# A change to a kernel

A Trainium2 kernel in raw Bass. Each change is traced through the code before it is run; then its result is given, and at the end why.

## The inputs

From the reference program:

~~~python
kernel_name = 'mk_sandwich_d1_jaxref_r8_332a55'
_drawn_inputs = setup_inputs
def setup_inputs(seed: int=0):
    np.random.seed(seed)
    _w = jnp.asarray
    def _L0_attn_setup():
        import jax, jax.numpy as jnp
        import numpy as np
        B, L, H, N2 = (8, 256, 128, 32)
        def s4_kernel(log_dt, C_re, C_im, log_A_re, A_im, L):
            dt = jnp.exp(log_dt)
            C = C_re + 1j * C_im
            A = -jnp.exp(log_A_re) + 1j * A_im
            dtA = A * dt[:, None]
            Ck = C * (jnp.exp(dtA) - 1.0) / A
            K = jnp.exp(dtA[:, :, None] * jnp.arange(L, dtype=jnp.float32))
            return 2.0 * jnp.einsum('hn,hnl->hl', Ck, K).real
        key = jax.random.key(seed)
        ks = jax.random.split(key, 8)
        return {'x': jax.random.normal(ks[0], (B, L, H), dtype=jnp.float32), 'log_dt': jax.random.uniform(ks[1], (H,), dtype=jnp.float32) * (np.log(0.1) - np.log(0.001)) + np.log(0.001), 'C_re': jax.random.normal(ks[2], (H, N2), dtype=jnp.float32), 'C_im': jax.random.normal(ks[3], (H, N2), dtype=jnp.float32), 'log_A_re': jax.random.normal(ks[4], (H, N2), dtype=jnp.float32), 'A_im': jnp.ones((H, N2), dtype=jnp.float32), 'D': jax.random.normal(ks[5], (H,), dtype=jnp.float32), 'W': jax.random.normal(ks[6], (2 * H, H), dtype=jnp.float32) * (1.0 / np.sqrt(H)), 'b': jax.random.normal(ks[7], (2 * H,), dtype=jnp.float32) * 0.01}
    _L0_attn_in = _L0_attn_setup()
    def _L0_ffn_setup():
        import jax, jax.numpy as jnp
        import numpy as np
        DIM = 128
        HIDDEN = 384
        SCALE = 1.0 / 127.0
        def _dequant(w_int, dtype):
            return w_int.astype(dtype) * jnp.asarray(SCALE, dtype)
        key = jax.random.key(seed)
        k_x, k_g, k_u, k_d = jax.random.split(key, 4)
        x = jax.random.normal(k_x, (4, 256, DIM), dtype=jnp.float32)
        w_gate = jax.random.randint(k_g, (HIDDEN, DIM), -127, 128, dtype=jnp.int32)
        w_up = jax.random.randint(k_u, (HIDDEN, DIM), -127, 128, dtype=jnp.int32)
        w_down = jax.random.randint(k_d, (DIM, HIDDEN), -127, 128, dtype=jnp.int32)
        return {'x': x, 'w_gate': w_gate, 'w_up': w_up, 'w_down': w_down}
    _L0_ffn_in = _L0_ffn_setup()
    _d = {'L0_attn_x': _L0_attn_in['x'], 'L0_attn_log_dt': _L0_attn_in['log_dt'], 'L0_attn_C_re': _L0_attn_in['C_re'], 'L0_attn_C_im': _L0_attn_in['C_im'], 'L0_attn_log_A_re': _L0_attn_in['log_A_re'], 'L0_attn_A_im': _L0_attn_in['A_im'], 'L0_attn_D': _L0_attn_in['D'], 'L0_attn_W': _L0_attn_in['W'], 'L0_attn_b': _L0_attn_in['b'], 'L0_ffn_w_gate': _L0_ffn_in['w_gate'], 'L0_ffn_w_up': _L0_ffn_in['w_up'], 'L0_ffn_w_down': _L0_ffn_in['w_down']}
    _x0 = _d['L0_attn_x']
    _d['L0_attn_x'] = jax.random.normal(jax.random.fold_in(jax.random.key(seed), 1), (8, 512, 128), dtype=_x0.dtype)
    del _x0
    return _d
def setup_inputs(seed=0):
    import zlib
    import numpy as np
    out = dict(_drawn_inputs(seed))
    spreads = {'L0_attn_A_im': (1.0, 0.2)}
    factors = {'L0_attn_b': 8.0}
    for name, (base, spread) in spreads.items():
        noise = np.random.default_rng([zlib.crc32(name.encode()), seed]).standard_normal(out[name].shape)
        drawn = base * np.exp(spread * noise) if base else spread * noise
        out[name] = jnp.asarray(drawn.astype(out[name].dtype))
    for name, factor in factors.items():
        out[name] = (out[name] * factor).astype(out[name].dtype)
    return out
~~~

## The kernel

This version passes the check below. Parts that the changes do not touch are left out, as marked.

~~~python
from contextlib import ExitStack
import numpy as np
import concourse.bass as bass
from concourse import mybir
B, L, H, N2 = 8, 512, 128, 32
HID = 384
P = 128
M = L // 2
MT = M // P
F = L
FT = F // P
T = L // P
J = HID // P
HQ = H // 2
NR = 32
NA = L // NR
NA1 = NA + 1
PAIR = 2
EPS = 1e-5
SCALE = 1.0 / 127.0
ROUND = 1.5 * 2.0**23
TWO_PI = 6.283185
UNIT = T * H
# ... lines 24 to 27 left out
ALU = mybir.AluOpType
ACT = mybir.ActivationFunctionType
def shape_constants():
# ... lines 31 to 41 left out
    gen = np.concatenate([np.tile(powers, (P, 1)), np.where(is_re, 0.25, 0.0), *signs, np.full((P, 1), np.pi / 2)], axis=1)
    out = {"fwd": fwd, "inv": inv, "rot": rot, "gen": gen, "ident": np.eye(P), "parts3": np.eye(3)}
    return {k: np.ascontiguousarray(v, dtype=np.float32) for k, v in out.items()}
def build(nc, d):
    es = ExitStack()
    with es:
        def sb(name, shape, dt=F32):
            return es.enter_context(nc.sbuf_tensor(name, shape, dt))
        def sem(name):
            return es.enter_context(nc.semaphore(name))
        x_tok = sb("x_tok", [P, B, T, H])
        u_tok = sb("u_tok", [P, B, T, H])
        fold = sb("fold", [P, 2, MT, B, H])
# ... lines 55 to 59 left out
        gen = sb("gen", [P, NA1 + NR + 5])
# ... lines 61 to 71 left out
        eps_t = sb("eps_t", [P, PAIR * T])
        zero_t = sb("zero_t", [P, PAIR * T])
        held = sb("held", [P, 1])
        small = sb("small", [P, 19, HQ])
# ... lines 76 to 87 left out
        GA, GB = HQ * NA1, HQ * NR
        pool_a = sb("pool_a", [P, 2 * GA + 2 * GA + GA])
        mag_a = pool_a[:, 0:GA].rearrange("p (h k) -> p h k", h=HQ)
        t_a = pool_a[:, GA:2 * GA]
# ... lines 92 to 99 left out
        mag_b, t_b, k_b = (pool_b[:, GB * k:GB * (k + 1)] for k in range(3))
# ... lines 101 to 114 left out
        bank = [es.enter_context(nc.psum_tensor(f"bank{i}", [P, 512], F32)) for i in range(8)]
        ssm_in, gen_in, fwd_in, inv_in, misc_in, ffn_in, setup_p, bias_step = (sem(n) for n in "ssm_in gen_in fwd_in inv_in misc_in ffn_in setup_p bias_step".split())
        bias_ready, w_half, ffn_w, ffn_wh, ffn_wl, g_exp, g_rate, g_arg_a = (sem(n) for n in "bias_ready w_half ffn_w ffn_wh ffn_wl g_exp g_rate g_arg_a".split())
        g_arg_b, g_mag_a, g_mag_b, g_ta, g_tb, g_tb_phase, g_ua, g_ka = (sem(n) for n in "g_arg_b g_mag_a g_mag_b g_ta g_tb g_tb_phase g_ua g_ka".split())
        g_fa, g_kb, g_fb, g_sin_a, g_sin_b, g_uv, g_sm, g_recip = (sem(n) for n in "g_fa g_kb g_fb g_sin_a g_sin_b g_uv g_sm g_recip".split())
        g_ck, g_b, g_pp, g_zero, k2_done, k2_out, kq_done, kq_out = (sem(n) for n in "g_ck g_b g_pp g_zero k2_done k2_out kq_done kq_out".split())
        kd_added, k_folded, kt_done, kt_out, kf_done, kr_turned, k_ready, ln1_bn = (sem(n) for n in "kd_added k_folded kt_done kt_out kf_done kr_turned k_ready ln1_bn".split())
        ln1_mv, ln1_step, ln1_rs, u_ready, fold_ready, fwd_done, fwd_out, terms = (sem(n) for n in "ln1_mv ln1_step ln1_rs u_ready fold_ready fwd_done fwd_out terms".split())
        re_done, terms_p, im_done, eo_done, odd_out, y_done, gelu_done, z_done = (sem(n) for n in "re_done terms_p im_done eo_done odd_out y_done gelu_done z_done".split())
        tanh_done, t_done, tu_done, bn2, mv2_s, step2, rs2, w2_done = (sem(n) for n in "tanh_done t_done tu_done bn2 mv2_s step2 rs2 w2_done".split())
        x1_done, bn3, mv3_s, step3, rs3_s, v_done, vt_done, vh_done = (sem(n) for n in "x1_done bn3 mv3_s step3 rs3_s v_done vt_done vh_done".split())
        vl_done, gu_done, silu_done, h_done, dn_done, bn4, mv4, step4 = (sem(n) for n in "vl_done gu_done silu_done h_done dn_done bn4 mv4 step4".split())
        rs4, w4_done, o_done, stored = (sem(n) for n in "rs4 w4_done o_done stored".split())
        x_in = [sem(f"x_in{j}") for j in range(B // PAIR)]
        pow_a, pow_b = gen[:, 0:NA1], gen[:, NA1:NA1 + NR]
        PH = NA1 + NR
        def rows(ap, n):
            return ap.unsqueeze(1).to_broadcast([P, n, ap.shape[1]])
        def cols(ap, n):
            return ap.unsqueeze(2).to_broadcast([P, ap.shape[1], n])
        def seq(ap, b):
            return ap[:, bass.ds(b, 1), :, :].rearrange("p a t h -> p (a t) h")
        def tile_of(ap, b, t):
            return ap[:, bass.ds(b, 1), t, :].rearrange("p a h -> p (a h)")
        def spectrum(c, b):
            return spec[:, c, :, bass.ds(b, 1), :].rearrange("p f a h -> p (f a) h")
        def fwd_bank(j, ft):
            return ft if j < 2 else 4 + ft
        def past(i, n):
            return not isinstance(i, int) or i >= n
        def unit_steps(eng, lo, hi, step):
            with eng.Fori(lo // 2, hi // 2) as k:
                step(2 * k, 0)
                step(2 * k + 1, 1)
        block = es.enter_context(nc.Block())
        @block.sync
        def _(sp):
            sp.dma_start(ssm[:], d["ssm"].rearrange("p (k h) -> p k h", k=5)).then_inc(ssm_in, 16)
            sp.dma_start(gen[:], d["gen"]).then_inc(gen_in, 16)
            xd = d["x"].rearrange("b (t p) h -> p b t h", p=P)
            def load_x(j):
                for b in range(PAIR * j, PAIR * j + PAIR):
                    sp.dma_start(x_tok[:, b], xd[:, b]).then_inc(x_in[j], 16)
            load_x(0)
            sp.dma_start(fwd[:], d["fwd"].rearrange("p (c t f) -> p c t f", c=2, t=MT)).then_inc(fwd_in, 16)
            load_x(1)
            sp.dma_start(bias3[:], d["b"]).then_inc(misc_in, 16)
            sp.dma_start(parts3[:], d["parts3"]).then_inc(misc_in, 16)
            sp.dma_start(ident[:], d["ident"]).then_inc(misc_in, 16)
            sp.dma_start(rot[:], d["rot"].rearrange("p (c t) -> p c t", c=3)).then_inc(misc_in, 16)
            sp.dma_start(d_col[:], d["d"]).then_inc(misc_in, 16)
            sp.dma_start(w_out[:], d["w"]).then_inc(misc_in, 16)
            load_x(2)
            sp.dma_start(w_int[:], d["ffn"]).then_inc(ffn_in, 16)
            load_x(3)
            sp.dma_start(inv[:], d["inv"].rearrange("p (c t m) -> p c t m", c=2, t=FT)).then_inc(inv_in, 16)
            od = d["out"].rearrange("b (t p) h -> p b t h", p=P)
            with sp.Fori(0, B) as i:
                sp.wait_ge(o_done, i + 1)
                sp.dma_start(od[:, bass.ds(i, 1)], x_tok[:, bass.ds(i, 1)]).then_inc(stored, 16)
            sp.wait_ge(stored, 16 * B)
        @block.gpsimd
        def _(pool):
            tt = nc.gpsimd.tensor_tensor
            nc.gpsimd.memset(half_neg[:], -0.5).then_inc(setup_p, 1)
            nc.gpsimd.memset(eps_t[:], EPS).then_inc(setup_p, 1)
            nc.gpsimd.memset(zero_t[:], 0.0).then_inc(setup_p, 1)
            nc.gpsimd.memset(ones3[:], 1.0).then_inc(setup_p, 1)
            nc.gpsimd.memset(p_mat, 0.0).then_inc(g_zero, 1)
            def rstd(n, mean_var, rs_, nb_, step, done):
                k = rs_.shape[1]
                tt(rs_, mean_var[:, :, 1], eps_t[:, 0:k], ALU.add).then_inc(step, 1)
                pool.wait_ge(step, 3 * n + 1)
                tt(rs_, rs_, half_neg[:, 0:k], ALU.pow).then_inc(step, 1)
                pool.wait_ge(step, 3 * n + 2)
                tt(nb_, mean_var[:, :, 0], rs_, ALU.mult).then_inc(step, 1)
                pool.wait_ge(step, 3 * n + 3)
                tt(nb_, zero_t[:, 0:k], nb_, ALU.subtract).then_inc(done, 1)
            def ln1_rstd(j):
                pool.wait_ge(ln1_mv, j + 1)
                if j >= 2:
                    pool.wait_ge(u_ready, j - 1)
                rstd(j, mv[:, j % 2], rs[:, j % 2], nb[:, j % 2], ln1_step, ln1_rs)
            def ln1_fold(j):
                pool.wait_ge(u_ready, j + 1)
                for mt in range(MT):
                    for c, op in ((0, ALU.add), (1, ALU.subtract)):
                        last = tt(fold[:, c, mt, bass.ds(PAIR * j, PAIR), :], u_tok[:, bass.ds(PAIR * j, PAIR), MT + mt, :],
                                  u_tok[:, bass.ds(PAIR * j, PAIR), mt, :], op)
                last.then_inc(fold_ready, 1)
            sm = [small[:, k] for k in range(19)]
            g_, w_, cr, ci = sm[0], ssm[:, 1], ssm[:, 2], ssm[:, 3]
            count = [0]
            def s_op(out, a, b, op):
                count[0] += 1
                tt(out, a, b, op).then_inc(g_sm, 1)
            def s_wait():
                pool.wait_ge(g_sm, count[0])
            pool.wait_ge(gen_in, 16)
            pool.wait_ge(g_rate, 2)
            tt(mag_b.rearrange("p (h r) -> p h r", h=HQ), cols(sm[2], NR), rows(pow_b, HQ), ALU.mult).then_inc(g_arg_b, 1)
            s_op(sm[6], g_, g_, ALU.mult)
            s_op(sm[7], w_, w_, ALU.mult)
            s_op(sm[8], cr, g_, ALU.mult)
            s_op(sm[9], ci, w_, ALU.mult)
            s_op(sm[10], cr, w_, ALU.mult)
            s_op(sm[11], ci, g_, ALU.mult)
            s_wait()
            s_op(sm[12], sm[6], sm[7], ALU.add)
            s_op(sm[14], sm[9], sm[8], ALU.subtract)
            s_op(sm[15], sm[10], sm[11], ALU.add)
            s_wait()
            pool.wait_ge(g_recip, 1)
            s_op(sm[14], sm[14], sm[13], ALU.mult)
            s_op(sm[15], sm[15], sm[13], ALU.mult)
            ln1_rstd(0)
            pool.wait_ge(g_mag_a, 1)
            pool.wait_ge(g_sin_a, 2)
            er = mag_a[:, :, NA]
            sin_a = k_a.rearrange("p v (h k) -> p v h k", h=HQ)
            s_op(sm[4], er, sin_a[:, 1, :, NA], ALU.mult)
            s_op(sm[5], er, sin_a[:, 0, :, NA], ALU.mult)
            s_wait()
            nc.gpsimd.tensor_scalar(sm[4], sm[4], -1.0, None, ALU.add).then_inc(g_sm, 1)
            count[0] += 1
            s_wait()
# ... lines 241 to 244 left out
            s_wait()
            tt(sm[16], sm[6], sm[7], ALU.add).then_inc(g_ck, 1)
            tt(sm[17], sm[8], sm[9], ALU.subtract).then_inc(g_ck, 1)
            ln1_fold(0)
            pool.wait_ge(g_mag_b, 1)
            pool.wait_ge(g_sin_b, 1)
            tt(b_mat, mag_b.rearrange("p (h r) -> p h r", h=HQ), k_b.rearrange("p (h r) -> p h r", h=HQ), ALU.mult).then_inc(g_b, 1)
            ln1_rstd(1)
            ln1_rstd(2)
            pool.wait_ge(ffn_w, 1)
            pool.wait_ge(ffn_wh, 1)
            tt(wl[:], w_ffn[:, 0:2 * HID], wh[:].bitcast(F32), ALU.subtract).then_inc(ffn_wl, 1)
            ln1_fold(1)
            ln1_fold(2)
            ln1_rstd(3)
            def product(i, s):
                pool.wait_ge(k_ready, 2)
                if past(i, 2):
                    pool.wait_ge(eo_done, i - 1)
                else:
                    pool.wait_ge(fwd_out, FT)
                if past(i, 1):
                    pool.wait_ge(im_done, i)
                tt(term_p[:, 0], spectrum(0, i), kspec[:, 1], ALU.mult).then_inc(terms_p, 1)
                tt(term_p[:, 1], spectrum(1, i), kspec[:, 0], ALU.mult).then_inc(terms_p, 1)
                pool.wait_ge(terms_p, 2 * i + 2)
                tt(yspec[:, s, 1], term_p[:, 0], term_p[:, 1], ALU.add).then_inc(im_done, 1)
            def rstd2(i, s):
                pool.wait_ge(mv2_s, i + 1)
                rstd(i, mv[:, s, 0:T], rs[:, s, 0:T], nb[:, s, 0:T], step2, rs2)
            def rstd3(i, s):
                pool.wait_ge(mv3_s, i + 1)
                rstd(i, mv3[:, s], rs3[:, s], nb3[:, s], step3, rs3_s)
            def rstd4(i, s):
                pool.wait_ge(mv4, i + 1)
                rstd(i, mv[:, s, 0:T], rs[:, s, 0:T], nb[:, s, 0:T], step4, rs4)
            product(0, 0)
            product(1, 1)
            ln1_fold(3)
            pool.wait_ge(fwd_out, 2 * FT)
            product(2, 0)
            def step(i, s):
                rstd2(i - 2, s)
                product(i + 2, s)
            product(3, 1)
            pool.wait_ge(fwd_out, FT * (B // PAIR))
            pool.wait_ge(u_ready, B // PAIR)
            unit_steps(pool, 2, B - 2, step)
            rstd2(B - 4, 0)
# ... lines 294 to 298 left out
            def ffn_step(i, s):
                rstd3(i + 2, s)
                rstd4(i - 1, 1 - s)
# ... lines 302 to 308 left out
        def _(act):
            a = nc.scalar.activation
            act.wait_ge(ssm_in, 16)
            a(small[:, 0], ssm[:, 0], ACT.Exp).then_inc(g_exp, 1)
            a(small[:, 1], ssm[:, 4], ACT.Exp).then_inc(g_exp, 1)
            act.wait_ge(g_arg_a, 1)
            a(mag_a, mag_a, ACT.Exp).then_inc(g_mag_a, 1)
            act.wait_ge(gen_in, 16)
            act.wait_ge(g_tb, 1)
            a(t_b, t_b, ACT.Identity, bias=gen[:, PH:PH + 1]).then_inc(g_tb_phase, 1)
            act.wait_ge(g_arg_b, 1)
            a(mag_b, mag_b, ACT.Exp).then_inc(g_mag_b, 1)
            def normalise(src, dst, rs_, nb_, done):
                n = rs_.shape[1]
                for t in range(n):
                    last = a(dst(t), src(t), ACT.Identity, scale=rs_[:, t:t + 1], bias=nb_[:, t:t + 1])
                last.then_inc(done, 1)
            def ln1_norm(j):
                act.wait_ge(ln1_rs, j + 1)
                normalise(lambda n: tile_of(x_tok, PAIR * j + n // T, n % T), lambda n: tile_of(u_tok, PAIR * j + n // T, n % T),
                          rs[:, j % 2], nb[:, j % 2], u_ready)
            def evacuate(j):
                for ft in range(FT):
                    act.wait_ge(fwd_done, FT * j + ft + 1)
                    a(spec[:, :, ft, PAIR * j:PAIR * j + PAIR, :], bank[fwd_bank(j, ft)][:].rearrange("p (c b h) -> p c b h", c=2, b=PAIR),
                      ACT.Copy).then_inc(fwd_out, 1)
            act.wait_ge(g_fa, 2)
            a(k_a[:, 0], k_a[:, 0], ACT.Sin, scale=TWO_PI).then_inc(g_sin_a, 1)
            a(k_a[:, 1], k_a[:, 1], ACT.Sin, scale=-TWO_PI, bias=gen[:, PH + 4:PH + 5]).then_inc(g_sin_a, 1)
            ln1_norm(0)
            act.wait_ge(g_fb, 1)
            a(k_b, k_b, ACT.Sin, scale=TWO_PI).then_inc(g_sin_b, 1)
            act.wait_ge(misc_in, 96)
            a(w_out[:, 0:H], w_out[:, 0:H], ACT.Copy, scale=0.5).then_inc(w_half, 1)
            act.wait_ge(ffn_in, 16)
            a(w_ffn[:], w_int[:], ACT.Copy, scale=SCALE).then_inc(ffn_w, 1)
            act.wait_ge(ffn_w, 1)
            a(wh[:], w_ffn[:, 0:2 * HID], ACT.Copy).then_inc(ffn_wh, 1)
            evacuate(0)
            for n in range(2):
                act.wait_ge(k2_done, n + 1)
                a(k2s[:, 16 * n:16 * n + 16, :], bank[4 + n][0:2 * NA, :].rearrange("p (h r) -> p h r", h=16),
                  ACT.Copy).then_inc(k2_out, 1)
            ln1_norm(1)
            ln1_norm(2)
            act.wait_ge(kt_done, 1)
            a(kfold_t.rearrange("p c t h -> p (c t h)"), bank[6][:], ACT.Copy).then_inc(kt_out, 1)
            evacuate(1)
            ln1_norm(3)
            def odd_copy(i, s):
                act.wait_ge(eo_done, i + 1)
                if past(i, 2):
                    act.wait_ge(y_done, i - 1)
                a(odd[:, s], bank[s][:, M:2 * M], ACT.Copy).then_inc(odd_out, 1)
            def gelu(i, s):
                act.wait_ge(y_done, i + 1)
                if past(i, 2):
                    act.wait_ge(z_done, i - 1)
                a(yact[:, s], ypre[:, s], ACT.Gelu).then_inc(gelu_done, 1)
            def tanh(i, s):
                act.wait_ge(z_done, i + 1)
                if past(i, 2):
                    act.wait_ge(t_done, i - 1)
                for k in range(2):
                    g = bank[2 + 2 * s + k][:].rearrange("p (t o) -> p t o", t=2)[:, :, H:2 * H]
                    last = a(th[:, s, 2 * k:2 * k + 2, :], g, ACT.Tanh, scale=0.5)
                last.then_inc(tanh_done, 1)
            def norm2(i, s):
                act.wait_ge(rs2, i + 1)
                normalise(lambda t: tbuf[:, s, t], lambda t: tbuf[:, s, t], rs[:, s, 0:T], nb[:, s, 0:T], w2_done)
            def norm3(i, s):
                act.wait_ge(rs3_s, i + 1)
                if past(i, 2):
                    act.wait_ge(vt_done, i - 1)
                normalise(lambda t: tile_of(x_tok, i, t), lambda t: vbuf[:, s, t], rs3[:, s], nb3[:, s], v_done)
            def norm4(i, s):
                act.wait_ge(rs4, i + 1)
                if past(i, 2):
                    act.wait_ge(o_done, i - 1)
                normalise(lambda t: bank[4 + s][:, H * t:H * t + H], lambda t: tbuf[:, s, t], rs[:, s, 0:T], nb[:, s, 0:T], w4_done)
            def v_high(i, s):
                act.wait_ge(vt_done, i + 1)
                if past(i, 2):
                    act.wait_ge(gu_done, J * i - J)
                a(vh[:, s], bank[6 + s][:], ACT.Copy).then_inc(vh_done, 1)
            def silu(i, s, j):
                n = J * i + j
                r = (J * s + j) % 2
                act.wait_ge(gu_done, n + 1)
                if past(n, 2):
                    act.wait_ge(h_done, n - 1)
                a(sg[:, r], bank[2 * r][:], ACT.Silu).then_inc(silu_done, 1)
            def step(i, s, older=True):
                odd_copy(i, s)
                gelu(i, s)
                tanh(i - 1, 1 - s)
                if older:
                    norm2(i - 2, s)
            odd_copy(0, 0)
            gelu(0, 0)
            evacuate(2)
            step(1, 1, older=False)
            evacuate(3)
            unit_steps(act, 2, B - 2, step)
            step(B - 2, 0)
            norm3(0, 0)
# ... lines 415 to 421 left out
            def ffn_step(i, s, prev=True, more=2):
                if prev:
                    silu(i, s, 0)
                if more >= 1:
                    v_high(i + 1, 1 - s)
                silu(i, s, 1)
                if more >= 2:
                    norm3(i + 2, s)
                silu(i, s, 2)
                if prev:
                    norm4(i - 1, 1 - s)
# ... lines 433 to 439 left out
        def _(dve):
            tt, ts, stt = nc.vector.tensor_tensor, nc.vector.tensor_scalar, nc.vector.scalar_tensor_tensor
            def moments(n, src, st_, mv_, bn, done):
                k = st_.shape[1]
                for t in range(k):
                    nc.vector.bn_stats(st_[:, t, :], src(t)).then_inc(bn, 1)
                dve.wait_ge(bn, n + k)
                nc.vector.memset(held[:], 0.0)
                for t in range(k):
                    last = nc.vector.bn_aggr(mv_[:, t, :], st_[:, t, :])
                last.then_inc(done, 1)
            def ln1_moments(j):
                dve.wait_ge(x_in[j], 16 * PAIR)
                if j >= 2:
                    dve.wait_ge(ln1_rs, j - 1)
                moments(PAIR * T * j, lambda n: tile_of(x_tok, PAIR * j + n // T, n % T), st[:, j % 2], mv[:, j % 2], ln1_bn, ln1_mv)
            dve.wait_ge(g_exp, 2)
            stt(small[:, 2], small[:, 0], -1.0, small[:, 1], ALU.mult, ALU.mult).then_inc(g_rate, 1)
            stt(small[:, 3], ssm[:, 1], float(1 / (2 * np.pi)), small[:, 1], ALU.mult, ALU.mult).then_inc(g_rate, 1)
            dve.wait_ge(g_rate, 2)
            dve.wait_ge(gen_in, 16)
            tt(mag_a, cols(small[:, 2, :], NA1), rows(pow_a, HQ), ALU.mult).then_inc(g_arg_a, 1)
            tt(t_b.rearrange("p (h r) -> p h r", h=HQ), cols(small[:, 3, :], NR), rows(pow_b, HQ), ALU.mult).then_inc(g_tb, 1)
            ln1_moments(0)
            dve.wait_ge(g_sm, 7)
            nc.vector.reciprocal(small[:, 13], small[:, 12]).then_inc(g_recip, 1)
            tt(t_a.rearrange("p (h k) -> p h k", h=HQ), cols(small[:, 3, :], NA1), rows(pow_a, HQ), ALU.mult).then_inc(g_ta, 1)
            dve.wait_ge(g_ta, 1)
            ts(k_a[:, 1], t_a, ROUND, -ROUND, ALU.add, ALU.add).then_inc(g_ka, 1)
            dve.wait_ge(g_ka, 1)
            tt(k_a[:, 0], t_a, k_a[:, 1], ALU.subtract).then_inc(g_fa, 1)
            dve.wait_ge(g_fa, 1)
            stt(k_a[:, 1], k_a[:, 0], -1.0, k_a[:, 0], ALU.mult, ALU.max).then_inc(g_fa, 1)
            dve.wait_ge(g_tb_phase, 1)
            ts(k_b, t_b, ROUND, -ROUND, ALU.add, ALU.add).then_inc(g_kb, 1)
            dve.wait_ge(g_kb, 1)
            tt(k_b, t_b, k_b, ALU.subtract).then_inc(g_fb, 1)
            dve.wait_ge(g_mag_a, 1)
            dve.wait_ge(g_sin_a, 2)
            sin_a = k_a.rearrange("p v (h k) -> p v h k", h=HQ)
            for v in range(2):
                tt(sin_a[:, v, :, 0:NA], mag_a[:, :, 0:NA], sin_a[:, v, :, 0:NA], ALU.mult).then_inc(g_uv, 1)
            dve.wait_ge(g_ck, 2)
            ts(small[:, 8], small[:, 16], gen[:, PH + 1:PH + 2], None, ALU.mult).then_inc(g_uv, 1)
            ts(small[:, 9], small[:, 16], gen[:, PH + 3:PH + 4], None, ALU.mult).then_inc(g_uv, 1)
            dve.wait_ge(g_uv, 4)
            stt(small[:, 10], small[:, 17], gen[:, PH + 3:PH + 4], small[:, 8], ALU.mult, ALU.add).then_inc(g_uv, 1)
            stt(small[:, 11], small[:, 17], gen[:, PH + 2:PH + 3], small[:, 9], ALU.mult, ALU.add).then_inc(g_uv, 1)
            dve.wait_ge(g_uv, 6)
            for v, c in ((1, 10), (0, 11)):
                tt(sin_a[:, v, :, 0:NA], sin_a[:, v, :, 0:NA], cols(small[:, c, :], NA), ALU.mult).then_inc(g_uv, 1)
            dve.wait_ge(g_uv, 8)
            dve.wait_ge(g_zero, 1)
            for q in range(2):
                pp = slice(64 * q, 64 * q + 64)
                tt(p_mat[pp, :, NA * q:NA * q + NA], sin_a[pp, 0, :, 0:NA], sin_a[pp, 1, :, 0:NA], ALU.add).then_inc(g_pp, 1)
            ln1_moments(1)
            ln1_moments(2)
            dve.wait_ge(misc_in, 96)
            bcount = [0]
            def b_op(ins):
                bcount[0] += 1
                ins.then_inc(bias_step, 1)
                dve.wait_ge(bias_step, bcount[0])
# ... lines 504 to 517 left out
            for n in range(2):
                dve.wait_ge(kq_done, n + 1)
                nc.vector.tensor_copy(kq[:, L * n:L * n + L], bank[4 + n][0:HQ, :]).then_inc(kq_out, 1)
            dve.wait_ge(kq_out, 2)
            kqv = kq.rearrange("p (r q a) -> p q a r", r=NR, q=2)
            tt(kq[:, 0:2 * NA:NA], kq[:, 0:2 * NA:NA], d_col[:], ALU.add).then_inc(kd_added, 1)
            dve.wait_ge(kd_added, 1)
            for q in range(2):
                high = kqv[:, q, NA // 2:NA, :]
                low = kqv[:, q, 0:NA // 2, :][:, ::-1, ::-1]
                for c, op in ((0, ALU.add), (1, ALU.subtract)):
                    tt(kfold[:, c, q].rearrange("p (a r) -> p a r", r=NR), high, low, op).then_inc(k_folded, 1)
            ln1_moments(3)
            dve.wait_ge(kf_done, 1)
            for c in range(2):
                tt(kspec[:, c], bank[4][:].rearrange("p (f h) -> p f h", f=FT), cols(rot[:, c], H), ALU.mult).then_inc(kr_turned, 1)
            dve.wait_ge(kf_done, 2)
            for c, k in ((0, 2), (1, 0)):
                dve.wait_ge(kr_turned, c + 1)
                for ft in range(FT):
                    last = stt(kspec[:, c, ft], bank[7][:, H * ft:H * ft + H], rot[:, k, ft:ft + 1], kspec[:, c, ft],
                               ALU.mult, ALU.add)
                last.then_inc(k_ready, 1)
            def product(i, s):
                if past(i, 2):
                    dve.wait_ge(eo_done, i - 1)
                else:
                    dve.wait_ge(fwd_out, FT)
                    dve.wait_ge(k_ready, 2)
                tt(term[:, s, 0], spectrum(0, i), kspec[:, 0], ALU.mult).then_inc(terms, 1)
                tt(term[:, s, 1], spectrum(1, i), kspec[:, 1], ALU.mult).then_inc(terms, 1)
                dve.wait_ge(terms, 2 * i + 2)
                tt(yspec[:, s, 0], term[:, s, 0], term[:, s, 1], ALU.subtract).then_inc(re_done, 1)
            def unfold(i, s):
                dve.wait_ge(odd_out, i + 1)
                if past(i, 2):
                    dve.wait_ge(gelu_done, i - 1)
                tt(ypre[:, s, M:L], bank[s][:, 0:M], odd[:, s], ALU.add)
                tt(ypre[:, s, 0:M], bank[s][:, 0:M], odd[:, s], ALU.subtract).then_inc(y_done, 1)
            def gated(i, s):
                dve.wait_ge(tanh_done, i + 1)
                if past(i, 2):
                    dve.wait_ge(x1_done, i - 1)
                for k in range(2):
                    a_ = bank[2 + 2 * s + k][:].rearrange("p (t o) -> p t o", t=2)[:, :, 0:H]
                    last = stt(tbuf[:, s, 2 * k:2 * k + 2, :], th[:, s, 2 * k:2 * k + 2, :], 1.0, a_, ALU.add, ALU.mult)
                last.then_inc(t_done, 1)
            def add_u(i, s):
                dve.wait_ge(t_done, i + 1)
                tt(tbuf[:, s], tbuf[:, s], seq(u_tok, i), ALU.add).then_inc(tu_done, 1)
            def moments2(i, s):
                dve.wait_ge(tu_done, i + 1)
                moments(T * i, lambda t: tbuf[:, s, t], st[:, s, 0:T], mv[:, s, 0:T], bn2, mv2_s)
            def add_x(i, s):
                dve.wait_ge(w2_done, i + 1)
                tt(seq(x_tok, i), seq(x_tok, i), tbuf[:, s], ALU.add).then_inc(x1_done, 1)
            def moments3(i, s):
                dve.wait_ge(x1_done, i + 1)
                moments(T * i, lambda t: tile_of(x_tok, i, t), st3[:, s], mv3[:, s], bn3, mv3_s)
            def v_low(i, s):
                dve.wait_ge(vh_done, i + 1)
                tt(vl[:, s], bank[6 + s][:], vh[:, s].bitcast(F32), ALU.subtract).then_inc(vl_done, 1)
            def hidden(i, s, j):
                n = J * i + j
                r = (J * s + j) % 2
                dve.wait_ge(silu_done, n + 1)
                if j == 0 and past(i, 2):
                    dve.wait_ge(dn_done, i - 1)
                tt(hb[:, s, j], sg[:, r], bank[2 * r + 1][:], ALU.mult).then_inc(h_done, 1)
            def moments4(i, s):
                dve.wait_ge(dn_done, i + 1)
                moments(T * i, lambda t: bank[4 + s][:, H * t:H * t + H], st[:, s, 0:T], mv[:, s, 0:T], bn4, mv4)
            def add_out(i, s):
                dve.wait_ge(w4_done, i + 1)
                tt(seq(x_tok, i), seq(x_tok, i), tbuf[:, s], ALU.add).then_inc(o_done, 1)
            def step(i, s, older=True, more=True):
                unfold(i, s)
                if more:
                    product(i + 2, s)
                gated(i - 1, 1 - s)
                add_u(i - 1, 1 - s)
                moments2(i - 1, 1 - s)
                if older:
                    add_x(i - 2, s)
            product(0, 0)
            product(1, 1)
            unfold(0, 0)
            dve.wait_ge(fwd_out, 2 * FT)
            product(2, 0)
            step(1, 1, older=False)
            dve.wait_ge(fwd_out, FT * (B // PAIR))
            unit_steps(dve, 2, B - 2, step)
            step(B - 2, 0, more=False)
# ... lines 611 to 642 left out
        def _(pe):
            mm = nc.tensor.matmul
            pe.wait_ge(fwd_in, 16)
            def forward(j, ft):
                if ft == 0:
                    pe.wait_ge(fold_ready, j + 1)
                if j == 1:
                    pe.wait_ge(fwd_out, ft + 1)
                if j == 2:
                    pe.wait_ge(k_ready, 2)
                    pe.wait_ge(kt_out, 1)
                if j == 3:
                    pe.wait_ge(fwd_out, 2 * FT + ft + 1)
                for c in range(2):
                    for mt in range(MT):
                        last = mm(bank[fwd_bank(j, ft)][:, PAIR * H * c:PAIR * H * (c + 1)], fwd[:, c, mt, P * ft:P * ft + P],
                                  fold[:, c, mt, PAIR * j:PAIR * j + PAIR, :].rearrange("p b h -> p (b h)"),
                                  start=(mt == 0), stop=(mt == MT - 1))
                last.then_inc(fwd_done, 1)
            for ft in range(FT):
                forward(0, ft)
            pe.wait_ge(g_b, 1)
            pe.wait_ge(g_pp, 2)
            for h in range(HQ):
                last = mm(bank[4 + h // 16][0:2 * NA, NR * (h % 16):NR * (h % 16) + NR], p_mat[:, h, :], b_mat[:, h, :],
                          start=True, stop=True)
# ... lines 669 to 672 left out
            for r in range(NR):
                last = nc.tensor.transpose(bank[4 + r // 16][0:HQ, 2 * NA * (r % 16):2 * NA * (r % 16) + 2 * NA],
                                           k2s[:, :, r], ident[0:2 * NA, 0:2 * NA])
                if r % 16 == 15:
                    last.then_inc(kq_done, 1)
            pe.wait_ge(k_folded, 4)
            for c in range(2):
                for mt in range(MT):
                    for q in range(2):
                        n = (c * MT + mt) * 2 + q
                        last = nc.tensor.transpose(bank[6][:, HQ * n:HQ * n + HQ], kfold[:, c, q, P * mt:P * mt + P],
                                                   ident[0:HQ, 0:HQ])
            last.then_inc(kt_done, 1)
            pe.wait_ge(kt_out, 1)
            for c in range(2):
                for ft in range(FT):
                    for mt in range(MT):
                        last = mm(bank[4 + 3 * c][:, H * ft:H * ft + H], fwd[:, c, mt, P * ft:P * ft + P], kfold_t[:, c, mt, :],
                                  start=(mt == 0), stop=(mt == MT - 1))
                last.then_inc(kf_done, 1)
            for ft in range(FT):
                forward(1, ft)
            def inverse(i, s):
                pe.wait_ge(re_done, i + 1)
                if past(i, 2):
                    pe.wait_ge(y_done, i - 1)
                else:
                    pe.wait_ge(fwd_out, FT + i + 1)
                for c in range(2):
                    if c == 1:
                        pe.wait_ge(im_done, i + 1)
                    for ft in range(FT):
                        last = mm(bank[s][:, M * c:M * c + M], yspec[:, s, c, ft, :], inv[:, c, ft, :],
                                  start=(ft == 0), stop=(ft == FT - 1))
                last.then_inc(eo_done, 1)
            def linear(i, s):
                pe.wait_ge(gelu_done, i + 1)
                if past(i, 2):
                    pe.wait_ge(t_done, i - 1)
                for t in range(T):
                    o = bank[2 + 2 * s + t // 2][:, 2 * H * (t % 2):2 * H * (t % 2) + 2 * H]
                    mm(o, ones3[:], bias_b[:, 2], start=True, stop=False)
                    last = mm(o, yact[:, s, P * t:P * t + P], w_out[:], start=False, stop=True)
                last.then_inc(z_done, 1)
            def turn_v(i, s):
                pe.wait_ge(v_done, i + 1)
                if past(i, 2):
                    pe.wait_ge(vl_done, i - 1)
                for t in range(T):
                    last = nc.tensor.transpose(bank[6 + s][:, P * t:P * t + P], vbuf[:, s, t, :], ident[:])
                last.then_inc(vt_done, 1)
# ... lines 724 to 736 left out
            def down(i, s):
                pe.wait_ge(h_done, J * i + J)
                if past(i, 2):
                    pe.wait_ge(w4_done, i - 1)
                for t in range(T):
                    for j in range(J):
                        last = mm(bank[4 + s][:, H * t:H * t + H], hb[:, s, j, P * t:P * t + P],
                                  w_ffn[:, 2 * HID + H * j:2 * HID + H * j + H], start=(j == 0), stop=(j == J - 1))
                last.then_inc(dn_done, 1)
            pe.wait_ge(inv_in, 16)
            inverse(0, 0)
            for ft in range(FT):
                forward(2, ft)
            pe.wait_ge(fwd_out, 2 * FT)
            pe.wait_ge(bias_ready, 1)
            pe.wait_ge(w_half, 1)
            pe.wait_ge(setup_p, 4)
            def step(i, s):
                inverse(i + 1, 1 - s)
                linear(i, s)
            step(0, 0)
            for ft in range(FT):
                forward(3, ft)
            pe.wait_ge(fwd_out, 4 * FT)
            step(1, 1)
            unit_steps(pe, 2, B - 2, step)
# ... lines 763 to 768 left out
            def ffn_step(i, s, prev=True, more=True):
                if prev:
                    gate_up(i, s, 0)
                if more:
                    turn_v(i + 1, 1 - s)
                gate_up(i, s, 1)
                if prev:
                    down(i - 1, 1 - s)
                gate_up(i, s, 2)
# ... lines 778 to 784 left out
def kernel(L0_attn_x, L0_attn_log_dt, L0_attn_C_re, L0_attn_C_im, L0_attn_log_A_re, L0_attn_A_im, L0_attn_D,
# ... lines 786 to 788 left out
    def spread(p):
        q = np.asarray(p).reshape(2, HQ, N2).transpose(0, 2, 1)
        return np.stack([q, q], axis=1).reshape(P, HQ)
# ... lines 792 to 805 left out
    d = {k[3:]: nc.dram_tensor(k, v.shape, mybir.dt.from_np(v.dtype), kind="ExternalInput").ap() for k, v in arrays.items()}
    d["out"] = nc.dram_tensor("out", (B, L, H), F32, kind="ExternalOutput").ap()
# ... lines 808 to 811 left out
~~~

## The check

Each version is built for the chip and then run in the instruction-level simulator with its race detector on. The run must end, and the outputs must be finite and agree with the reference within bounds. A version can fail by a data race, a semaphore race, a deadlock, NaN or inf, wrong values, a read of memory that it has not written, or a refusal by the build. The simulator fills memory that was never written with NaN and refuses most reads of bytes that still belong to an earlier tile. The race detector takes semaphore waits and drains, with what follows from them, as order. Queue order serves between TensorE's matmuls and transposes, except in the row-tile case below; on another engine it does not order a compute instruction's write after an earlier compute instruction's read, whatever the distance. It also counts as data races, when nothing orders them, two engines on one PSUM bank and 32-partition quadrant, reads included; two matmuls from different row tiles of one tiling mode into one bank and quadrant; and two Pool instructions in which different Q7 cores both read or both write the same 16 partitions, the cores being counted from each operand's start partition. A wait on an engine's compute instruction covers its earlier compute instructions. Most reads of SBUF or PSUM bytes last written under another tensor's name are refused, padding included.

## Change 1, to the kernel above

~~~diff
--- before.py
+++ after.py
@@ -119,7 +119,7 @@
         g_fa, g_kb, g_fb, g_sin_a, g_sin_b, g_uv, g_sm, g_recip = (sem(n) for n in "g_fa g_kb g_fb g_sin_a g_sin_b g_uv g_sm g_recip".split())
         g_ck, g_b, g_pp, g_zero, k2_done, k2_out, kq_done, kq_out = (sem(n) for n in "g_ck g_b g_pp g_zero k2_done k2_out kq_done kq_out".split())
         kd_added, k_folded, kt_done, kt_out, kf_done, kr_turned, k_ready, ln1_bn = (sem(n) for n in "kd_added k_folded kt_done kt_out kf_done kr_turned k_ready ln1_bn".split())
-        ln1_mv, ln1_step, ln1_rs, u_ready, fold_ready, fwd_done, fwd_out, terms = (sem(n) for n in "ln1_mv ln1_step ln1_rs u_ready fold_ready fwd_done fwd_out terms".split())
+        ln1_mv, ln1_step, ln1_rs, u_ready, fold_ready, fold0_ready, fwd_done, fwd_out, terms = (sem(n) for n in "ln1_mv ln1_step ln1_rs u_ready fold_ready fold0_ready fwd_done fwd_out terms".split())
         re_done, terms_p, im_done, eo_done, odd_out, y_done, gelu_done, z_done = (sem(n) for n in "re_done terms_p im_done eo_done odd_out y_done gelu_done z_done".split())
         tanh_done, t_done, tu_done, bn2, mv2_s, step2, rs2, w2_done = (sem(n) for n in "tanh_done t_done tu_done bn2 mv2_s step2 rs2 w2_done".split())
         x1_done, bn3, mv3_s, step3, rs3_s, v_done, vt_done, vh_done = (sem(n) for n in "x1_done bn3 mv3_s step3 rs3_s v_done vt_done vh_done".split())
@@ -138,8 +138,14 @@
             return ap[:, bass.ds(b, 1), t, :].rearrange("p a h -> p (a h)")
         def spectrum(c, b):
             return spec[:, c, :, bass.ds(b, 1), :].rearrange("p f a h -> p (f a) h")
+        def fold_pair(tt, j, done):
+            b = slice(PAIR * j, PAIR * j + PAIR)
+            for mt in range(MT):
+                for c, op in ((0, ALU.add), (1, ALU.subtract)):
+                    last = tt(fold[:, c, mt, b, :], u_tok[:, b, MT + mt, :], u_tok[:, b, mt, :], op)
+            last.then_inc(done, 1)
         def fwd_bank(j, ft):
-            return ft if j < 2 else 4 + ft
+            return ft if j < 3 else (5, 6, 4, 7)[ft]
         def past(i, n):
             return not isinstance(i, int) or i >= n
         def unit_steps(eng, lo, hi, step):
@@ -150,12 +156,12 @@
         @block.sync
         def _(sp):
             sp.dma_start(ssm[:], d["ssm"].rearrange("p (k h) -> p k h", k=5)).then_inc(ssm_in, 16)
-            sp.dma_start(gen[:], d["gen"]).then_inc(gen_in, 16)
             xd = d["x"].rearrange("b (t p) h -> p b t h", p=P)
             def load_x(j):
                 for b in range(PAIR * j, PAIR * j + PAIR):
                     sp.dma_start(x_tok[:, b], xd[:, b]).then_inc(x_in[j], 16)
             load_x(0)
+            sp.dma_start(gen[:], d["gen"]).then_inc(gen_in, 16)
             sp.dma_start(fwd[:], d["fwd"].rearrange("p (c t f) -> p c t f", c=2, t=MT)).then_inc(fwd_in, 16)
             load_x(1)
             sp.dma_start(bias3[:], d["b"]).then_inc(misc_in, 16)
@@ -197,11 +203,7 @@
                 rstd(j, mv[:, j % 2], rs[:, j % 2], nb[:, j % 2], ln1_step, ln1_rs)
             def ln1_fold(j):
                 pool.wait_ge(u_ready, j + 1)
-                for mt in range(MT):
-                    for c, op in ((0, ALU.add), (1, ALU.subtract)):
-                        last = tt(fold[:, c, mt, bass.ds(PAIR * j, PAIR), :], u_tok[:, bass.ds(PAIR * j, PAIR), MT + mt, :],
-                                  u_tok[:, bass.ds(PAIR * j, PAIR), mt, :], op)
-                last.then_inc(fold_ready, 1)
+                fold_pair(nc.gpsimd.tensor_tensor, j, fold_ready)
             sm = [small[:, k] for k in range(19)]
             g_, w_, cr, ci = sm[0], ssm[:, 1], ssm[:, 2], ssm[:, 3]
             count = [0]
@@ -213,6 +215,7 @@
             pool.wait_ge(gen_in, 16)
             pool.wait_ge(g_rate, 2)
             tt(mag_b.rearrange("p (h r) -> p h r", h=HQ), cols(sm[2], NR), rows(pow_b, HQ), ALU.mult).then_inc(g_arg_b, 1)
+            ln1_rstd(0)
             s_op(sm[6], g_, g_, ALU.mult)
             s_op(sm[7], w_, w_, ALU.mult)
             s_op(sm[8], cr, g_, ALU.mult)
@@ -224,10 +227,10 @@
             s_op(sm[14], sm[9], sm[8], ALU.subtract)
             s_op(sm[15], sm[10], sm[11], ALU.add)
             s_wait()
+            ln1_rstd(1)
             pool.wait_ge(g_recip, 1)
             s_op(sm[14], sm[14], sm[13], ALU.mult)
             s_op(sm[15], sm[15], sm[13], ALU.mult)
-            ln1_rstd(0)
             pool.wait_ge(g_mag_a, 1)
             pool.wait_ge(g_sin_a, 2)
             er = mag_a[:, :, NA]
@@ -245,18 +248,17 @@
             s_wait()
             tt(sm[16], sm[6], sm[7], ALU.add).then_inc(g_ck, 1)
             tt(sm[17], sm[8], sm[9], ALU.subtract).then_inc(g_ck, 1)
-            ln1_fold(0)
+            ln1_rstd(2)
+            ln1_fold(1)
             pool.wait_ge(g_mag_b, 1)
             pool.wait_ge(g_sin_b, 1)
             tt(b_mat, mag_b.rearrange("p (h r) -> p h r", h=HQ), k_b.rearrange("p (h r) -> p h r", h=HQ), ALU.mult).then_inc(g_b, 1)
-            ln1_rstd(1)
-            ln1_rstd(2)
+            ln1_fold(2)
+            ln1_rstd(3)
             pool.wait_ge(ffn_w, 1)
             pool.wait_ge(ffn_wh, 1)
             tt(wl[:], w_ffn[:, 0:2 * HID], wh[:].bitcast(F32), ALU.subtract).then_inc(ffn_wl, 1)
-            ln1_fold(1)
-            ln1_fold(2)
-            ln1_rstd(3)
+            ln1_fold(3)
             def product(i, s):
                 pool.wait_ge(k_ready, 2)
                 if past(i, 2):
@@ -280,7 +282,6 @@
                 rstd(i, mv[:, s, 0:T], rs[:, s, 0:T], nb[:, s, 0:T], step4, rs4)
             product(0, 0)
             product(1, 1)
-            ln1_fold(3)
             pool.wait_ge(fwd_out, 2 * FT)
             product(2, 0)
             def step(i, s):
@@ -313,11 +314,6 @@
             a(small[:, 1], ssm[:, 4], ACT.Exp).then_inc(g_exp, 1)
             act.wait_ge(g_arg_a, 1)
             a(mag_a, mag_a, ACT.Exp).then_inc(g_mag_a, 1)
-            act.wait_ge(gen_in, 16)
-            act.wait_ge(g_tb, 1)
-            a(t_b, t_b, ACT.Identity, bias=gen[:, PH:PH + 1]).then_inc(g_tb_phase, 1)
-            act.wait_ge(g_arg_b, 1)
-            a(mag_b, mag_b, ACT.Exp).then_inc(g_mag_b, 1)
             def normalise(src, dst, rs_, nb_, done):
                 n = rs_.shape[1]
                 for t in range(n):
@@ -327,34 +323,42 @@
                 act.wait_ge(ln1_rs, j + 1)
                 normalise(lambda n: tile_of(x_tok, PAIR * j + n // T, n % T), lambda n: tile_of(u_tok, PAIR * j + n // T, n % T),
                           rs[:, j % 2], nb[:, j % 2], u_ready)
-            def evacuate(j):
-                for ft in range(FT):
+            def evacuate(j, lo=0, hi=FT):
+                for ft in range(lo, hi):
                     act.wait_ge(fwd_done, FT * j + ft + 1)
                     a(spec[:, :, ft, PAIR * j:PAIR * j + PAIR, :], bank[fwd_bank(j, ft)][:].rearrange("p (c b h) -> p c b h", c=2, b=PAIR),
                       ACT.Copy).then_inc(fwd_out, 1)
+            ln1_norm(0)
+            act.wait_ge(gen_in, 16)
+            act.wait_ge(g_tb, 1)
+            a(t_b, t_b, ACT.Identity, bias=gen[:, PH:PH + 1]).then_inc(g_tb_phase, 1)
+            act.wait_ge(g_arg_b, 1)
+            a(mag_b, mag_b, ACT.Exp).then_inc(g_mag_b, 1)
             act.wait_ge(g_fa, 2)
             a(k_a[:, 0], k_a[:, 0], ACT.Sin, scale=TWO_PI).then_inc(g_sin_a, 1)
             a(k_a[:, 1], k_a[:, 1], ACT.Sin, scale=-TWO_PI, bias=gen[:, PH + 4:PH + 5]).then_inc(g_sin_a, 1)
-            ln1_norm(0)
+            ln1_norm(1)
             act.wait_ge(g_fb, 1)
             a(k_b, k_b, ACT.Sin, scale=TWO_PI).then_inc(g_sin_b, 1)
+            evacuate(0)
+            ln1_norm(2)
             act.wait_ge(misc_in, 96)
             a(w_out[:, 0:H], w_out[:, 0:H], ACT.Copy, scale=0.5).then_inc(w_half, 1)
             act.wait_ge(ffn_in, 16)
             a(w_ffn[:], w_int[:], ACT.Copy, scale=SCALE).then_inc(ffn_w, 1)
             act.wait_ge(ffn_w, 1)
             a(wh[:], w_ffn[:, 0:2 * HID], ACT.Copy).then_inc(ffn_wh, 1)
-            evacuate(0)
+            evacuate(1)
             for n in range(2):
                 act.wait_ge(k2_done, n + 1)
                 a(k2s[:, 16 * n:16 * n + 16, :], bank[4 + n][0:2 * NA, :].rearrange("p (h r) -> p h r", h=16),
                   ACT.Copy).then_inc(k2_out, 1)
-            ln1_norm(1)
-            ln1_norm(2)
+            ln1_norm(3)
+            evacuate(2, 0, 2)
             act.wait_ge(kt_done, 1)
             a(kfold_t.rearrange("p c t h -> p (c t h)"), bank[6][:], ACT.Copy).then_inc(kt_out, 1)
-            evacuate(1)
-            ln1_norm(3)
+            evacuate(2, 2, 4)
+            evacuate(3, 0, 2)
             def odd_copy(i, s):
                 act.wait_ge(eo_done, i + 1)
                 if past(i, 2):
@@ -406,9 +410,8 @@
                     norm2(i - 2, s)
             odd_copy(0, 0)
             gelu(0, 0)
-            evacuate(2)
+            evacuate(3, 2, 4)
             step(1, 1, older=False)
-            evacuate(3)
             unit_steps(act, 2, B - 2, step)
             step(B - 2, 0)
             norm3(0, 0)
@@ -456,14 +459,17 @@
             dve.wait_ge(g_exp, 2)
             stt(small[:, 2], small[:, 0], -1.0, small[:, 1], ALU.mult, ALU.mult).then_inc(g_rate, 1)
             stt(small[:, 3], ssm[:, 1], float(1 / (2 * np.pi)), small[:, 1], ALU.mult, ALU.mult).then_inc(g_rate, 1)
+            ln1_moments(0)
             dve.wait_ge(g_rate, 2)
             dve.wait_ge(gen_in, 16)
             tt(mag_a, cols(small[:, 2, :], NA1), rows(pow_a, HQ), ALU.mult).then_inc(g_arg_a, 1)
             tt(t_b.rearrange("p (h r) -> p h r", h=HQ), cols(small[:, 3, :], NR), rows(pow_b, HQ), ALU.mult).then_inc(g_tb, 1)
-            ln1_moments(0)
+            ln1_moments(1)
+            tt(t_a.rearrange("p (h k) -> p h k", h=HQ), cols(small[:, 3, :], NA1), rows(pow_a, HQ), ALU.mult).then_inc(g_ta, 1)
+            dve.wait_ge(u_ready, 1)
+            fold_pair(tt, 0, fold0_ready)
             dve.wait_ge(g_sm, 7)
             nc.vector.reciprocal(small[:, 13], small[:, 12]).then_inc(g_recip, 1)
-            tt(t_a.rearrange("p (h k) -> p h k", h=HQ), cols(small[:, 3, :], NA1), rows(pow_a, HQ), ALU.mult).then_inc(g_ta, 1)
             dve.wait_ge(g_ta, 1)
             ts(k_a[:, 1], t_a, ROUND, -ROUND, ALU.add, ALU.add).then_inc(g_ka, 1)
             dve.wait_ge(g_ka, 1)
@@ -474,6 +480,7 @@
             ts(k_b, t_b, ROUND, -ROUND, ALU.add, ALU.add).then_inc(g_kb, 1)
             dve.wait_ge(g_kb, 1)
             tt(k_b, t_b, k_b, ALU.subtract).then_inc(g_fb, 1)
+            ln1_moments(2)
             dve.wait_ge(g_mag_a, 1)
             dve.wait_ge(g_sin_a, 2)
             sin_a = k_a.rearrange("p v (h k) -> p v h k", h=HQ)
@@ -493,8 +500,7 @@
             for q in range(2):
                 pp = slice(64 * q, 64 * q + 64)
                 tt(p_mat[pp, :, NA * q:NA * q + NA], sin_a[pp, 0, :, 0:NA], sin_a[pp, 1, :, 0:NA], ALU.add).then_inc(g_pp, 1)
-            ln1_moments(1)
-            ln1_moments(2)
+            ln1_moments(3)
             dve.wait_ge(misc_in, 96)
             bcount = [0]
             def b_op(ins):
@@ -527,7 +533,6 @@
                 low = kqv[:, q, 0:NA // 2, :][:, ::-1, ::-1]
                 for c, op in ((0, ALU.add), (1, ALU.subtract)):
                     tt(kfold[:, c, q].rearrange("p (a r) -> p a r", r=NR), high, low, op).then_inc(k_folded, 1)
-            ln1_moments(3)
             dve.wait_ge(kf_done, 1)
             for c in range(2):
                 tt(kspec[:, c], bank[4][:].rearrange("p (f h) -> p f h", f=FT), cols(rot[:, c], H), ALU.mult).then_inc(kr_turned, 1)
@@ -645,14 +650,11 @@
             pe.wait_ge(fwd_in, 16)
             def forward(j, ft):
                 if ft == 0:
-                    pe.wait_ge(fold_ready, j + 1)
-                if j == 1:
-                    pe.wait_ge(fwd_out, ft + 1)
-                if j == 2:
-                    pe.wait_ge(k_ready, 2)
-                    pe.wait_ge(kt_out, 1)
+                    pe.wait_ge(fold_ready if j else fold0_ready, max(j, 1))
+                if j == 1 or j == 2:
+                    pe.wait_ge(fwd_out, FT * (j - 1) + ft + 1)
                 if j == 3:
-                    pe.wait_ge(fwd_out, 2 * FT + ft + 1)
+                    pe.wait_ge(*((kq_out, 2), (kt_out, 1), (k_ready, 2), (k_ready, 2))[ft])
                 for c in range(2):
                     for mt in range(MT):
                         last = mm(bank[fwd_bank(j, ft)][:, PAIR * H * c:PAIR * H * (c + 1)], fwd[:, c, mt, P * ft:P * ft + P],
@@ -661,6 +663,8 @@
                 last.then_inc(fwd_done, 1)
             for ft in range(FT):
                 forward(0, ft)
+            for ft in range(FT):
+                forward(1, ft)
             pe.wait_ge(g_b, 1)
             pe.wait_ge(g_pp, 2)
             for h in range(HQ):
@@ -675,6 +679,8 @@
                                            k2s[:, :, r], ident[0:2 * NA, 0:2 * NA])
                 if r % 16 == 15:
                     last.then_inc(kq_done, 1)
+            forward(2, 0)
+            forward(2, 1)
             pe.wait_ge(k_folded, 4)
             for c in range(2):
                 for mt in range(MT):
@@ -683,6 +689,7 @@
                         last = nc.tensor.transpose(bank[6][:, HQ * n:HQ * n + HQ], kfold[:, c, q, P * mt:P * mt + P],
                                                    ident[0:HQ, 0:HQ])
             last.then_inc(kt_done, 1)
+            forward(2, 2)
             pe.wait_ge(kt_out, 1)
             for c in range(2):
                 for ft in range(FT):
@@ -690,14 +697,15 @@
                         last = mm(bank[4 + 3 * c][:, H * ft:H * ft + H], fwd[:, c, mt, P * ft:P * ft + P], kfold_t[:, c, mt, :],
                                   start=(mt == 0), stop=(mt == MT - 1))
                 last.then_inc(kf_done, 1)
-            for ft in range(FT):
-                forward(1, ft)
+            forward(2, 3)
+            forward(3, 0)
+            forward(3, 1)
             def inverse(i, s):
                 pe.wait_ge(re_done, i + 1)
                 if past(i, 2):
                     pe.wait_ge(y_done, i - 1)
                 else:
-                    pe.wait_ge(fwd_out, FT + i + 1)
+                    pe.wait_ge(fwd_out, 2 * FT + i + 1)
                 for c in range(2):
                     if c == 1:
                         pe.wait_ge(im_done, i + 1)
@@ -745,9 +753,9 @@
                 last.then_inc(dn_done, 1)
             pe.wait_ge(inv_in, 16)
             inverse(0, 0)
-            for ft in range(FT):
-                forward(2, ft)
-            pe.wait_ge(fwd_out, 2 * FT)
+            forward(3, 2)
+            forward(3, 3)
+            pe.wait_ge(fwd_out, 3 * FT)
             pe.wait_ge(bias_ready, 1)
             pe.wait_ge(w_half, 1)
             pe.wait_ge(setup_p, 4)
@@ -755,8 +763,6 @@
                 inverse(i + 1, 1 - s)
                 linear(i, s)
             step(0, 0)
-            for ft in range(FT):
-                forward(3, ft)
             pe.wait_ge(fwd_out, 4 * FT)
             step(1, 1)
             unit_steps(pe, 2, B - 2, step)
~~~

### Trace

1. The hunks, in order.
 - Semaphores: `fold0_ready` is added; nine targets and nine names in the string.
 - Helpers: `fold_pair(tt, j, done)` is added; `fwd_bank` gives banks 0..3 for j < 3 and (5, 6, 4, 7) for j = 3.
 - SP: the `gen` load moves behind `load_x(0)`.
 - Pool: `ln1_fold` calls `fold_pair`; fold 0 leaves Pool; `ln1_rstd(0..3)` and folds 1, 2, 3 move earlier (mv, rs, nb, eps_t, fold).
 - ACT: `ln1_norm` and `evacuate` are reordered, and `evacuate` takes a range.
 - DVE: `ln1_moments` moves earlier, `t_a` moves up, and fold 0 is added.
 - PE: `forward` has new waits and places; `inverse` and the tail waits use new `fwd_out` values.

2. LayerNorm slots. `ln1_moments(j)` still runs in order 0, 1, 2, 3, so the bn threshold 8j+8 is met only by its own increments. For j=2, `dve.wait_ge(ln1_rs, j - 1)` waits for 1, after Pool read mv[0]; Pool had waited on ln1_mv 1, which covers the st[0] reads. For j=3 it waits for 2. `ln1_rstd(2)` waits for u_ready 1, so ACT has read rs[0] and nb[0]; j=3 waits for 2. Step values 3n+1 to 3n+3 keep their order. These slots are closed.

3. Who orders eps_t before `ln1_rstd(0)`? Formerly `s_wait()` preceded it, and a wait on g_sm covers the earlier memsets. Now Pool issues memsets of half_neg, eps_t, zero_t, ones3 and p_mat, then the mag_b product, then `tt(rs_, mean_var[:, :, 1], eps_t[:, 0:k], ALU.add)`. The intervening waits are gen_in, g_rate 2 and ln1_mv 1, from DMA and DVE; DVE has waited on nothing from Pool. No semaphore orders this read after the eps_t write. half_neg is read after `pool.wait_ge(step, 3 * n + 1)`, which covers the memsets, and zero_t later still.
 Both accesses cover all partitions from 0, so each Q7 core reads what it wrote itself. The Trainium skill's GPSIMD page says core k starts N+1 when it finishes its share of N, and puts the stale-read danger on partitions written by a different core. Three memsets and one product stand between. The check denies queue order to a write after a read; this is a read after a write. On the machine the value is right; whether the detector asks for a wait here is the remaining doubt.

4. Fold 0 on DVE. `dve.wait_ge(u_ready, 1)` precedes the reads of u_tok for pair 0. Its last instruction increments fold0_ready, and that covers the other three. PE waits `fold0_ready, 1` for j=0. For j=1, 2, 3, `max(j, 1)` gives fold_ready 1, 2, 3, incremented by Pool folds 1, 2, 3 in that order. Each fold writes its own columns. Operands are plain SBUF tensors starting at partition 0, legal on DVE.

5. Early chain, tested for a cycle. DVE: g_exp, x_in[0], moments 0, gen_in, mag_a, t_b, moments 1, t_a, then u_ready 1. Pool reaches `ln1_rstd(0)` after g_rate and ln1_mv 1. ACT reaches `ln1_norm(0)` after g_arg_a and raises u_ready to 1. DVE folds, then waits g_sm 7, which Pool reaches with six products plus sm[12]. Pool's `ln1_rstd(1)` needs ln1_mv 2, already issued by DVE before the fold. g_recip, g_fa and g_sin_a then follow, with g_tb_phase issued by ACT before g_fa. No cycle.

6. Middle chain. ACT `ln1_norm(1)` needs ln1_rs 2: available. `evacuate(0)` needs fwd_done 1..4 from fold 0. `ln1_norm(2)` needs ln1_rs 3; Pool gets there after g_ck, and DVE issues moments 2 before waiting on g_ck. Pool fold 1 needs u_ready 2; b_mat needs g_sin_b, issued before `evacuate(0)`; fold 2 needs u_ready 3; `ln1_rstd(3)` needs moments 3, issued after g_pp. ffn_w and ffn_wh come from ACT before `evacuate(1)`. `ln1_norm(3)` needs ln1_rs 4, which Pool reaches without ACT's later work. Fold 3 then has u_ready 4.

7. PE counts. fwd_done goes 4, 8, then 9, 10 before the kfold transposes, 11 after them, 12, 13, 14 after kf, and 15, 16 after `inverse(0, 0)`. ACT consumes in that order: evacuate(2, 0, 2), kt, evacuate(2, 2, 4) at 11, 12, evacuate(3, 0, 2) at 13, 14, then odd_copy and gelu of 0, then 15, 16. `forward(2, 2)` needs fwd_out 7, already there. PE's kt_out wait needs ACT past fwd_done 10: issued before. The last forwards need k_ready 2, which DVE sets without waiting for fwd_out 16. No cycle.

8. Banks of forward. For j=1, bank ft waits fwd_out ft+1; for j=2, 4+ft+1. So bank 0 at j=2 waits for 5, the first evacuation of j=1. For j=3, bank 5 waits kq_out 2, the last DVE read of the kq transposes; bank 6 waits kt_out 1, the ACT read; banks 4 and 7 wait k_ready 2, after `kspec` has read both. kf writes only banks 4 and 7, so 5 and 6 are free then. Each c half opens its own group after the earlier half is complete, so clearing bits with `start` harms no partial sum.

9. Later banks. `inverse(0, 0)` in bank 0 waits fwd_out 9, the evacuation of `forward(2, 0)`; `inverse(1, 1)` in bank 1 waits 10. `linear(0, 0)` uses banks 2 and 3 behind fwd_out 12, after evacuate(2, 2, 4). `linear(1, 1)` uses banks 4 and 5 behind fwd_out 16. Old thresholds 5 and 8 would have been too low; the new ones match.

10. Spectrum readers. DVE and Pool products 0 and 1 need pair 0; k_ready and fwd_out 4 precede. Products 2 and 3 follow fwd_out 8, pair 1 complete. Pair 2 and 3 products follow fwd_out 16. The removed Pool fold 3 took no wait that the products relied on; it now stands earlier with u_ready 4.

11. Aliases inside the pools and some PE and DVE lines are left out; no verdict is drawn from them. SBUF allocation does not grow, and one more semaphore leaves the printed total below the 256 on the core, of which some are reserved.

12. Weighing. All new thresholds, banks and slots close by a printed line, and no wait cycle appears. The riskiest access is eps_t in `ln1_rstd(0)`: same engine, same cores, a read after a write four instructions back, closed by each Q7 core's in-order work rather than a semaphore. If the detector demands a wait there, the failure is a data race. The forecast is a pass, with that doubt kept.

Verdict before the run: it passes the check (chance of passing: 58 in 100).

### Result

The version failed with a data race.

~~~text
RaceCondition: Single-core race (core 0)
READ(eps_t) without proper synchronization with prior op WRITE(eps_t) which is Pool instruction #6, but this READ is only synchronized with Pool instructions through #4.
Prior Instruction I-96 :  PL Memset out=[dt.float32@eps_t_set:[[8, 128], [1, 8]]] mode=Const constant=925353388  update:S[setup_p]++1
Current Instruction I-104 :  PL TensorTensor wait:S[ln1_mv]>=1 out=[dt.float32@rs_set:[[16, 128], [1, 8]]] in=[dt.float32@mv_set+1:[[32, 128], [2, 8]], dt.float32@eps_t_set:[[8, 128], [1, 8]]] op=AluOpType.add  update:S[ln1_step]++1
~~~

## Trying a fix

Step 3 located this: I-104, the first add of `ln1_rstd(0)`, reads `eps_t`, written by I-96, Pool instruction #6, while its waits reach only #4. Its doubt is settled: queue order does not suffice. A wait on `setup_p` for 4 covers `half_neg`, `eps_t` and `zero_t`.

~~~diff
--- before.py
+++ after.py
@@ -216,4 +216,5 @@
             pool.wait_ge(g_rate, 2)
             tt(mag_b.rearrange("p (h r) -> p h r", h=HQ), cols(sm[2], NR), rows(pow_b, HQ), ALU.mult).then_inc(g_arg_b, 1)
+            pool.wait_ge(setup_p, 4)
             ln1_rstd(0)
             s_op(sm[6], g_, g_, ALU.mult)
~~~

The four printed memsets raise `setup_p` to 4 with no wait before them, so the new wait cannot close a cycle and orders all three constant tiles before `ln1_rstd(0)`. Later calls follow it in Pool's program. No count or space changes. The LayerNorm slots, PSUM banks and `fwd_out` thresholds recount cleanly; the remaining risk is a race in the left-out aliases that this early failure hid. Chance of passing: 85 in 100.

The patched version passed the check.

The run confirms that the one added wait closes the reported race and that no further fault shows in the simulator; the patched version was not run on a chip. The patch is a real order and cures the fault. Its threshold of 4 also makes Pool wait for the `zero_t` and `ones3` memsets. The reordering stays whole.

## Why change 1 failed

The rule comes from the check: the race detector takes semaphore waits and drains as order, and queue order serves between TensorE's matmuls and transposes, except in the row-tile case, so this read after a write on Pool needs a wait or an explicit drain. Before the change, `s_wait()` on `g_sm` stood before `ln1_rstd(0)`, and a wait on an engine's compute instruction covers its earlier compute instructions, the memsets included.

On a chip, the Trainium skill's GPSIMD page locates the stale read where a different core wrote the partitions. Here both operands start at partition 0 and span 128 partitions, so each core reads its own writes; harm is unclear (not run).

The trace in hindsight. Step 3 found the exact pair and the missing semaphore ("No semaphore orders this read after the eps_t write"), then let it go. It took the check's remark about "a write after an earlier read" as if it excused a read after a write, although the check also says that the detector takes semaphore waits and drains as order and grants queue order to TensorE's matmuls and transposes, except in the row-tile case. That text names no order that covers this pair, so a race was the likelier forecast.

"On the machine the value is right" was claimed too firmly: it was inferred from a hazard between different cores, and no chip run backs it. Step 12 repeated this as "closed by each Q7 core's in-order work". Its "four instructions back" is also a miscount: four instructions stand between, so the write is five back.

Step 3's "Three memsets and one product stand between" is right: `zero_t`, `ones3`, `p_mat` and the `mag_b` product.

Step 1's count of nine targets and nine names holds. The thresholds checked in steps 7 to 9 agree with the printed code.

To carry over. When a block moves earlier on the queue of an engine other than TensorE, list the waits it leaves behind and find, for each tile it reads that the same engine wrote, a semaphore wait or a drain, or what follows from one, that covers the write; here the same queue and the same cores did not satisfy the race detector.
